# A change to a kernel

A Trainium2 kernel in raw Bass. Each change is traced through the code before it is run; then its result is given, and at the end why.

## The inputs

The reference program's inputs, by name, type and shape:

~~~text
x: float32 [8, 256, 128]
cond_8: float32 [8, 8]
L0_cond_weight: float32 [8, 128, 128]
L0_cond_mask: float32 [128, 128]
L0_cond_bias: float32 [128]
L0_ffn_gate_w: float32 [128, 8]
L0_ffn_Wg: float32 [8, 128, 352]
L0_ffn_Wu: float32 [8, 128, 352]
L0_ffn_Wd: float32 [8, 352, 128]
L0_ffn_Sg: float32 [128, 176]
L0_ffn_Su: float32 [128, 176]
L0_ffn_Sd: float32 [176, 128]
L1_cond_skill_gate: float32 [8, 128, 512]
L1_cond_skill_up: float32 [8, 128, 512]
L1_cond_skill_down: float32 [8, 512, 128]
L1_cond_shared_gate: float32 [128, 512]
L1_cond_shared_up: float32 [128, 512]
L1_cond_shared_down: float32 [512, 128]
L1_ffn_in_proj_w: float32 [384, 128]
L1_ffn_in_proj_b: float32 [384]
L1_ffn_out_proj_w: float32 [128, 128]
L1_ffn_out_proj_b: float32 [128]
L1_ffn_ln1_g: float32 [128]
L1_ffn_ln1_b: float32 [128]
L1_ffn_ln2_g: float32 [128]
L1_ffn_ln2_b: float32 [128]
L1_ffn_wg: float32 [128, 8]
L1_ffn_w1: float32 [8, 128, 512]
L1_ffn_b1: float32 [8, 512]
L1_ffn_w2: float32 [8, 512, 128]
L1_ffn_b2: float32 [8, 128]
~~~

## The kernel

This version passes the check below. Parts that the changes do not touch are left out, as marked.

~~~python
from contextlib import ExitStack
import concourse.bass as bass
from concourse import mybir
import numpy as np
ALU = mybir.AluOpType
ACT = mybir.ActivationFunctionType
AX = mybir.AxisListType
F32 = mybir.dt.float32
F32R = mybir.dt.float32r
F16 = mybir.dt.float16
BF16 = mybir.dt.bfloat16
I32 = mybir.dt.int32
U32 = mybir.dt.uint32
P = 128
B, N, D = 8, 256, 128
T = B * N
NT = T // P
E = 8
# ... lines 19 to 21 left out
F1 = 512
C1 = F1 // P
# ... lines 24 to 29 stand in the diff
BIG = 3.0e38
EPS = 1e-5
SKILL_SCALE = 1.0 / 12.0
BLK = 4
NB = NT // BLK
# ... lines 35 to 42 left out
def shape_constants():
    k = np.arange(P)[:, None]
    m = np.arange(P)[None, :]
    c = np.zeros((P, CONST_W), np.float32)
    def put(name, a):
        c[:, CONST[name][0]:CONST[name][1]] = a
    put("ident", k == m)
    put("iota", m + 0 * k)
    put("before", k < m)
# ... lines 52 to 58 stand in the diff
    put("ones", 1.0)
    put("eye8", np.eye(E).reshape(1, -1) + 0 * k)
    put("own_group", k // E == np.arange(G)[None, :])
    put("repeat8", (k < E) & (m % E == k))
    return c
def block_kernel(nc, xT_d, x_d, cond_d, cw_d, cmask_d, cbias_d, vecs_d, const_d, gate_d, wgu_d, wd_d,
                 sgu_d, sd_d, wexp_d, wsh_d, w1_d, w2_d, b1_d, b2_d, wqkv_d, wo_d, bqkv_d, wg_d, cols1_d, out_d):
    with ExitStack() as ctx:
        def sb(name, shape, dt=F32):
            return ctx.enter_context(nc.sbuf_tensor(name, shape, dt))
        def sem(name):
            return ctx.enter_context(nc.semaphore(name))
        bank = [ctx.enter_context(nc.psum_tensor(f"bank{i}", [P, 512], F32)) for i in range(8)]
# ... lines 72 to 75 left out
        xT = sb("xT", [P, T])
        y_bc = sb("y_bc", [P, B * E])
# ... lines 78 to 85 stand in the diff
        sd = sb("sd", [SC, 2, D])
        wk = [sb(f"wk{k}", [P, 3 * F1]) for k in range(2)]
# ... lines 88 to 91 left out
        wqkv = sb("wqkv", [P, 3 * D])
        wo = sb("wo", [P, D])
        bqkv = sb("bqkv", [P, 3])
        wg = sb("wg", [P, E])
# ... lines 96 to 99 left out
        h0r = sb("h0r", [P, NT, D])
# ... lines 101 to 151 left out
        cols1 = sb("cols1", [P, 2])
        half1 = sb("half1", [P, 2, D])
        x1t = sb("x1t", [P, 2, 2, D])
        gl = acts[:, 0:2]
        hb = acts[:, 2:4]
        zT = xT
        W12 = wbt[:].rearrange("p b d -> p (b d)")
        b1w2 = acts[:, 0:2].rearrange("p a (e d) -> p (a e) d", e=E // 2)
        c_e = sb("c_e", [E, D])
        c_ge = sb("c_ge", [P, D])
# ... lines 162 to 179 stand in the diff
        nrm = batches(prod_flat[:, 0:1024])
        part = prod_flat.rearrange("p (a e d) -> p a e d", a=4, e=E // 2)
# ... lines 182 to 184 left out
        rs1 = sb("rs1", [P, 2, BLK])
# ... lines 186 to 188 left out
        shift1 = sb("shift1", [P, 2, BLK])
        y1T = cw[:, :, :, :].rearrange("p a e d -> p (a e) d")
        lg1 = lg
# ... lines 192 to 199 left out
        sm1 = sb("sm1", [P, 6, G])
        gkT = sb("gkT", [P, P])
# ... lines 202 to 208 stand in the diff
                tiles_ctx.enter_context(nc.sbuf_tensor(name, shape, dt)) for name, shape, dt in (
                    ("wgu", [P, E * 2 * F0], F32), ("wd", [P, E, 3, D], F32), ("sgl", [SC, 2, 512], F32),
                    ("ohhi", [P, 2 * NT, SLOT_TILES], F16), ("xg", [P, 4, D], F32), ("hid", [P, 2, 3 * P], F32),
                    ("ysb", [P, 4, D], F32)))
        with ExitStack() as gemma_ctx:
# ... lines 214 to 217 left out
            x1T_hi, x1T_lo = (gemma_ctx.enter_context(nc.sbuf_tensor(f"x1T_{part}", [P, 2, N], F32R))
                              for part in ("hi", "lo"))
            hb_hi, hb_lo = (gemma_ctx.enter_context(nc.sbuf_tensor(f"hb_{part}", [P, 2, 512], F32R))
# ... lines 221 to 226 stand in the diff
        s_dve = sem("dve_chain")
        s_wb, s_h0p, s_r0p, s_h0, s_h0r, s_h0st, s_lgp = (
            sem(n) for n in ("cond_weights", "h0T_product", "h0_rows_product", "h0T_ready",
                             "h0_rows_ready", "h0_rows_stored", "logits_product"))
        s_ssu, s_sde = sem("shared_up_copied"), sem("shared_down_copied")
        s_pool = sem("pool_chain")
        s_castb, s_taken, s_pre, s_dlt, s_edl, s_onehot, s_tab, s_slots, s_pos = (
            sem(n) for n in ("constants_cast", "taken_ready", "prefix_product", "gap_ready",
                             "gap_exp", "onehots_ready", "slot_table_product", "slots_ready",
                             "positions_ready"))
        s_cd, s_ce, s_cr = sem("cond_gap_ready"), sem("cond_exp"), sem("cond_router_ready")
        s_w12p, s_w12, s_cp, s_c8, s_c2p, s_cge = (
            sem(n) for n in ("w12_product", "w12_ready", "c_product", "c_ready",
                             "c_repeat_product", "c_repeat_ready"))
        s_sgp, s_ssl, s_sact, s_sdp, s_xs = (
            sem(n) for n in ("shared_gu", "shared_silu", "shared_act", "shared_down", "xs_ready"))
        s_hpad = sem("hid_padding")
        s_xg = [sem(f"xg_in{i}") for i in range(4)]
        s_X, s_xe, s_G, s_sl, s_hm, s_H, s_he, s_D, s_ye = (
            sem(n) for n in ("xg_turned", "xgT_ready", "gu_product", "silu_ready", "hid_ready",
                             "hid_turned", "hidT_ready", "down_product", "y_ready"))
        s_yst = [sem(f"y_stored{i}") for i in range(4)]
        s_yg = [sem(f"yg_in{i}") for i in range(2)]
        s_half, s_x1, s_x1st, s_x1p, s_x1T = (
            sem(n) for n in ("x1_half", "x1_ready", "x1_stored", "x1_turned", "x1T_ready"))
        s_x1h = sem("x1_half_rows")
        s_wk = [sem(f"skill_gate_up_in{k}") for k in range(2)]
        s_wd = [sem(f"skill_down_in{k}") for k in range(2)]
        s_whi = [sem(f"gate_up_hi{k}") for k in range(3)]
        s_wlo = [sem(f"gate_up_lo{k}") for k in range(2)]
        s_dhi = [sem(f"down_hi{k}") for k in range(3)]
        s_dlo = [sem(f"down_lo{k}") for k in range(2)]
        s_lo0, s_hhi, s_hlo = sem("first_lo"), sem("gemma_hid_hi"), sem("gemma_hid_lo")
        s_x1lo, s_b1w2, s_words = sem("x1T_lo_ready"), sem("b1_w2_terms"), sem("expert_words")
        s_gu1, s_gl, s_m1, s_dn, s_z = (
# ... lines 262 to 273 stand in the diff
                             "norm2_scaled", "last_final_ready"))
        s_l1, s_gap1, s_e1, s_oh1, s_loc, s_gk, s_gkp, s_gkT, s_bp, s_base = (
            sem(n) for n in ("moe_logits", "moe_gap", "moe_exp", "moe_onehot", "moe_location",
                             "moe_gates", "gates_turned", "gatesT_ready", "bias_product",
                             "base_ready"))
        s_x1g, s_cblk, s_ym, s_fo, s_lgc, s_part, s_psum = (
            sem(n) for n in ("x1_grouped_in", "cblk_ready", "moe_product", "final_ready",
                             "moe_logits_copied", "moe_parts_ready", "moe_parts_summed"))
        s_fsta = sem("out_stored_by_scalar")
        s_fst = [sem(f"out_stored{i}") for i in range(2)]
        group = lambda ap, g: ap[:, P * g:P * g + P]
        block = ctx.enter_context(nc.Block())
        def store_out(engine, batches_of_groups, members, stored):
            for q in batches_of_groups:
                if q < NB - 1:
                    engine.wait_ge(s_fo, q + 1)
                for j in members:
# ... lines 291 to 293 left out
                    engine.dma_start(out_d[:, GN * g:GN * g + GN, :], fin[:, q % 2, j, :]).then_inc(stored[q % 2], 16)
# ... lines 295 to 371 left out
        def _(pool):
            nc.gpsimd.memset(hid[:], 0.0).then_inc(s_hpad, 1)
            pool.wait_ge(s_const, 16)
            nc.gpsimd.tensor_copy(before_b[:], K("before")).then_inc(s_castb, 1)
            nc.gpsimd.tensor_copy(ones_b[:], K("ones")).then_inc(s_castb, 1)
            nc.gpsimd.tensor_copy(ident_b[:], K("ident")).then_inc(s_castb, 1)
            nc.gpsimd.tensor_copy(mask_b[:], K("mask").unsqueeze(1).broadcast_to([P, H, P])).then_inc(s_castb, 1)
# ... lines 379 to 415 left out
            def split_lo(b, k, which, hi, lo, hi_ready, lo_ready):
                pool.wait_ge(hi_ready[k], b + 1)
                nc.gpsimd.tensor_tensor(lo[k][:], wk[k][:, which], hi[k][:].bitcast(F32), ALU.subtract).then_inc(lo_ready[k], 1)
# ... lines 419 to 422 left out
            for b in range(1, B):
                split_lo(b, 1, slice(0, 2 * F1), w_hi, w_lo, s_whi, s_wlo)
                for k in range(2):
                    split_lo(b, k, slice(2 * F1, 3 * F1), d_hi, d_lo, s_dhi, s_dlo)
                if b + 2 < B:
                    gather_results(b + 2)
                for g in range((b - 1) * G // (B - 1), b * G // (B - 1)):
# ... lines 430 to 435 stand in the diff
            def link(ins):
                chain[0] += 1
                ins.then_inc(s_pool, 1)
                pool.wait_ge(s_pool, chain[0])
            def newton_steps(q):
                w, z, v = rs1[:, q % 2], newton[:, q % 2], var_e[:, q % 2]
# ... lines 442 to 446 left out
            def rows(vec):
                return vec.unsqueeze(1).broadcast_to([P, BLK, D])
            def scale_and_shift(q):
# ... lines 450 to 455 stand in the diff
                if q == 0:
                    pool.wait_ge(s_x1g, 16 * B)
                    nc.gpsimd.tensor_tensor(x1g[:], x1g[:], n2_bc.unsqueeze(1).broadcast_to([P, G, D]), ALU.add).then_inc(s_xb, 1)
# ... lines 459 to 477 left out
        def _(act):
            act.wait_ge(s_cond, 80)
            for blk in range(NB):
                act.wait_ge(s_h0p, blk + 1)
                nc.scalar.activation(h0T[:, 512 * blk:512 * blk + 512], bank[blk % 2][:], ACT.Identity,
                                     bias=cbias[:]).then_inc(s_h0, 1)
# ... lines 484 to 530 left out
            def x1T_copy(b, par):
                act.wait_ge(s_x1p, b + 1)
                nc.scalar.activation(x1T_hi[:, par], bank[6 + par][:, 0:N], ACT.Copy).then_inc(s_x1T, 1)
            def split_hi(b, k, raw, first=False):
                act.wait_ge(s_wk[k] if k < 2 else s_wsh, 16 * b + 16)
                if not first:
                    act.wait_ge(s_gu1, b * 6 - 6 + 2 * (k + 1))
                nc.scalar.activation(w_hi[k][:], raw[:, 0:2 * F1], ACT.Copy).then_inc(s_whi[k], 1)
            def gelu(b, hh, ring):
                act.wait_ge(s_gu1, b * 6 + (hh + 1))
                if ring:
                    act.wait_ge(s_m1, b * 6 + (hh - 1))
# ... lines 543 to 550 stand in the diff
                    act.wait_ge(s_dn, b * 6 - 6 + 2 * (k + 1))
                nc.scalar.activation(d_hi[k][:], raw[:, 2 * F1:], ACT.Copy).then_inc(s_dhi[k], 1)
            def hid_hi(b, hh, ring):
                act.wait_ge(s_m1, b * 6 + (hh + 1))
                if ring:
                    act.wait_ge(s_dn, b * 6 + (hh - 1))
                nc.scalar.activation(hb_hi[:, hh % 2], hb[:, hh % 2], ACT.Copy).then_inc(s_hhi, 1)
            def act_row(b, par, first=False, last=False):
                for hh in range(6):
                    if hh == 2 and not first:
                        z_copy(b - 1)
                    if hh > 0:
                        hid_hi(b, hh - 1, not (first and hh <= 2))
                    elif not first:
                        hid_hi(b - 1, 5, True)
                    gelu(b, hh, not (first and hh < 2))
                    if hh < 2 and not first:
                        split_down_hi(b, hh, wk[hh])
                    if hh == 3 and not last:
                        split_hi(b + 1, 0, wk[0])
                    if hh == 4 and not last:
                        x1T_copy(b + 1, 1 - par)
                    if hh == 5 and not last:
                        split_hi(b + 1, 1, wk[1])
            act.wait_ge(s_D, SLOT_TILES)
            for k, raw in enumerate((*wk, wsh)):
                split_hi(0, k, raw, first=True)
                split_down_hi(0, k, raw, first=True)
            nc.scalar.activation(warm[:], cbias[:], ACT.Gelu_apprx_tanh)
            act.wait_ge(s_w12p, 1)
            for i in range(2):
                nc.scalar.activation(W12[:, 512 * i:512 * i + 512], bank[2 + i][:], ACT.Copy).then_inc(s_w12, 1)
            x1T_copy(0, 0)
            act.wait_ge(s_c2p, 1)
            nc.scalar.activation(c_ge[:], bank[5][:, 0:P], ACT.Copy).then_inc(s_cge, 1)
            act_row(0, 0, first=True)
# ... lines 587 to 589 left out
                    act_row(bp * 2 + u, u)
            act_row(B - 2, 0)
            act_row(B - 1, 1, last=True)
            hid_hi(B - 1, 5, True)
# ... lines 594 to 640 stand in the diff
            nc.scalar.activation(gkT[:], bank[3][:, 0:P], ACT.Copy).then_inc(s_gkT, 1)
            def normalise2(q):
# ... lines 643 to 645 left out
                for j in range(BLK):
                    nc.scalar.activation(nrm2[:, q % 2, j], macc[:, q % 2, j], ACT.Identity,
                                         bias=shift1[:, q % 2, j:j + 1], scale=rs1[:, q % 2, j:j + 1]).then_inc(s_nr2, 1)
            def base_copy(blk):
                act.wait_ge(s_bp, blk + 1)
                nc.scalar.activation(base[:, BLK * blk:BLK * blk + BLK],
                                     bank[4 + blk][:].rearrange("p (g d) -> p g d", g=BLK), ACT.Copy).then_inc(s_base, 1)
            base_copy(0)
            act.wait_ge(s_gk, 1)
            for g in range(G):
# ... lines 656 to 658 left out
                for e in range(E // 2):
                    nc.scalar.activation(part[:, g % 4, e], bank[2 * (g % 4) + 1][:, D * e:D * e + D], ACT.Copy,
                                         scale=gk[:, g, E // 2 + e:E // 2 + e + 1]).then_inc(s_part, 1)
# ... lines 662 to 671 left out
        def _(pe):
            ident = K("ident")
            mm = nc.tensor.matmul
# ... lines 675 to 680 left out
            def keep_warm(count, target, source):
                for _ in range(count):
                    mm(target[:], source[:, 0:P], source[:, 0:BLK * P], start=True, stop=True)
            mask_flat = mask_b[:].rearrange("p h k -> p (h k)")
# ... lines 685 to 855 left out
            def gemma_down(b, hh, first):
# ... lines 857 to 862 left out
                for c in range(2):
# ... lines 864 to 866 left out
                    mm(o, d_hi[k][:, a:a + P], hb_hi[:, hh % 2, n], start=(hh == 0 and c == 0), stop=False,
                       skip_group_check=True)
# ... lines 869 to 884 left out
            mm(bank[5][:, 0:D], K("repeat8")[0:E], c_e[:], start=True, stop=True).then_inc(s_c2p, 1)
            pe.wait_ge(s_w12, 2)
            pe_row(0, 0, first=True)
# ... lines 888 to 892 left out
            pe_row(B - 1, 1, last=True)
            gemma_down(B - 1, 4, False)
# ... lines 895 to 905 stand in the diff
                              start=True, stop=True)
                last.then_inc(s_qkp, 1)
                for j in range(BLK):
# ... lines 909 to 991 stand in the diff
                   skip_group_check=True)
            pe.wait_ge(s_oh1, 1)
            flat = lambda t: t[:].rearrange("p g e -> p (g e)")
            mm(bank[2][:, 0:P], rowm["row_before"][:], flat(tsum_b), start=True, stop=False)
            mm(bank[2][:, 0:P], rowm["row_same"][:], flat(exb), start=False, stop=False)
            mm(bank[2][:, 0:P], rowm["row_same_before"][:], flat(oh1b), start=False, stop=True).then_inc(s_loc, 1)
            keep_warm(3, bank[3], mask_flat)
            pe.wait_ge(s_gk, 1)
            pe.transpose(bank[3][:, 0:P], flat(gk), ident).then_inc(s_gkp, 1)
            pe.wait_ge(s_gkT, 1)
            pe.wait_ge(s_cblk, 1)
            for blk in range(NB):
                for j in range(BLK):
                    last = mm(bank[4 + blk][:, P * j:P * j + P], gkT[:], cblk[:, BLK * blk + j], start=False, stop=True,
                              skip_group_check=True)
# ... lines 1007 to 1017 left out
        def _(dve):
            v = nc.vector
            chain = [0]
            def link(ins):
                chain[0] += 1
                ins.then_inc(s_dve, 1)
                dve.wait_ge(s_dve, chain[0])
            def row(ap, n):
                return ap.unsqueeze(1).broadcast_to([P, n, ap.shape[-1]])
            def col(ap, n=E):
                return ap.unsqueeze(2).broadcast_to([P, ap.shape[-1], n])
# ... lines 1029 to 1035 left out
            def row_stats(src, q):
                for j in range(BLK):
                    chain[0] += 1
                    v.bn_stats(st1[:, q % 2, j], src[:, q % 2, j]).then_inc(s_dve, 1)
                return chain[0]
            def row_moments(q, stats):
                dve.wait_ge(s_dve, stats)
                for j in range(BLK):
                    ins = v.bn_aggr(mv1[:, q % 2, j], st1[:, q % 2, j])
                link(ins)
                chain[0] += 1
                v.tensor_scalar(var_e[:, q % 2], mv1[:, q % 2, :, 1], EPS, None, ALU.add).then_inc(s_dve, 1)
                return chain[0]
            def first_guess(q, variances):
                dve.wait_ge(s_dve, variances)
                w = rs1[:, q % 2]
                link(v.tensor_scalar(w.bitcast(I32), var_e[:, q % 2].bitcast(I32), 1, None, ALU.logical_shift_right))
                return v.tensor_scalar(w.bitcast(I32), w.bitcast(I32), -1.0, float(0x5f3759df), ALU.mult, ALU.add)
            def moments(src, q):
                return first_guess(q, row_moments(q, row_stats(src, q)))
            def last_normalise(src, out, q):
                w, z, h = rs1[:, q % 2], newton[:, q % 2], half_var[:, q % 2]
                link(v.tensor_scalar(h, var_e[:, q % 2], -0.5, None, ALU.mult))
                for _ in range(3):
                    link(v.tensor_tensor(z, w, w, ALU.mult))
                    link(v.tensor_tensor(z, z, h, ALU.mult))
                    link(v.scalar_tensor_tensor(out=w, in0=z, scalar=1.5, in1=w, op0=ALU.add, op1=ALU.mult))
                for j in range(BLK):
                    ins = v.tensor_scalar(out[:, q % 2, j], src[:, q % 2, j], mv1[:, q % 2, j, 0:1],
                                          rs1[:, q % 2, j:j + 1], ALU.subtract, ALU.mult)
                return ins
# ... lines 1067 to 1289 left out
            for k, raw in enumerate((*wk, wsh)):
                split_lo(0, k, raw, s_lo0)
                dve.wait_ge(s_dhi[k], 1)
                v.tensor_tensor(d_lo[k][:], raw[:, 2 * F1:], d_hi[k][:].bitcast(F32), ALU.subtract).then_inc(s_lo0, 1)
# ... lines 1294 to 1303 left out
            dve_row(B - 2, 0, 64 * (B // 2), B - 2)
            dve_row(B - 1, 1, None, None, last=True)
# ... lines 1306 to 1371 stand in the diff
            dve.wait_ge(s_e1, 1)
            first_max(e1[:], G, sm1[:, 1], sm1[:, 2], oh1[:], Q[:])
# ... lines 1374 to 1380 left out
            dve.sem_inc(s_oh1, 1)
# ... lines 1382 to 1389 left out
            v.tensor_tensor(gk[:], oh1[:], col(sm1[:, 4]), ALU.mult).then_inc(s_gk, 1)
# ... lines 1391 to 1428 left out
def kernel(**a):
# ... lines 1430 to 1439 left out
    def gemma(gate, up, down):
        d = np.moveaxis(down.reshape(-1, C1, P, D), 2, 1).reshape(-1, P, C1 * D)
        return np.concatenate([gate.reshape(-1, D, F1), up.reshape(-1, D, F1), d], axis=2)
    c = {k[3:]: v for k, v in a.items() if k.startswith("L1_")}
    ins = {
        "xT": x.T,
        "x_rows": x,
        "cond": a["cond_8"],
# ... lines 1448 to 1454 stand in the diff
        "wgu": np.moveaxis(np.concatenate([a["L0_ffn_Wg"], a["L0_ffn_Wu"]], axis=2), 1, 0).reshape(D, E * 2 * F0),
        "wd": wd,
        "sgu": np.concatenate([a["L0_ffn_Sg"], a["L0_ffn_Su"]], axis=1),
# ... lines 1458 to 1480 left out
~~~

## The check

Each version is built for the chip and then run in the instruction-level simulator with its race detector on. The run must end, and the outputs must be finite and agree with the reference within bounds. A version can fail by a data race, a semaphore race, a deadlock, NaN or inf, wrong values, a read of memory that it has not written, or a refusal by the build. The simulator fills memory that was never written with NaN and refuses most reads of bytes that still belong to an earlier tile.

## Change 1, to the kernel above

~~~diff
--- before.py
+++ after.py
@@ -24,6 +24,7 @@
 C2 = 512 // P
 H, HD = 4, 32
 G, GN = 16, 16
+SUB, SN = 4, 4
 CAP = T // E
 SLOT_TILES = 2 * T // P + E - 1
 ROUNDS = -(-SLOT_TILES // 4)
@@ -52,7 +53,7 @@
     put("row_before", k // GN < m // GN)
     put("row_same", k // GN == m // GN)
     put("row_same_before", (k // GN == m // GN) & (k < m))
-    put("mask", np.where((k - m) % GN == 0, 0.0, -1.0e30))
+    put("mask", np.where((k - m) % SN == 0, 0.0, -1.0e30))
     put("token", k + P * np.arange(NT)[None, :])
     put("tile_start", P * np.arange(SLOT_TILES)[None, :] + 0 * k)
     put("restart", (np.arange(E * G)[None, :] % G != 0) + 0 * k)
@@ -78,8 +79,8 @@
         cw = sb("cw", [P, 2, E, P])
         cmask = sb("cmask", [P, P])
         cbias = sb("cbias", [P, 1])
-        vecs = sb("vecs", [P, 5, P])
-        cbias_bc, bv_bc, bo_bc, g2_bc, n2_bc = (vecs[:, i, :] for i in range(5))
+        vecs = sb("vecs", [P, 4, P])
+        cbias_bc, bo_bc, g2_bc, n2_bc = (vecs[:, i, :] for i in range(4))
         const = sb("const", [P, CONST_W])
         gate_w = sb("gate_w", [P, E])
         sgu = sb("sgu", [P, 2 * FS])
@@ -162,18 +163,16 @@
         qT = h0T
         bq_s = sb("bq_s", [P, 1])
         kz = w12in[:, :, :, :, :].rearrange("p a e c d -> p (a e c d)").rearrange(
-            "p (g h k) -> p g h k", g=G, h=H)
+            "p (g s h k) -> p g s h k", g=G, s=SUB, h=H)
         mask_b = sb("mask_b", [P, H, P], BF16)
         ident_b = sb("ident_b", [P, P], BF16)
-        nmax = sb("nmax", [P, 2, H])
-        pr = gl.rearrange("p a (h k) -> p a h k", h=H)
-        den = sb("den", [P, 2, H])
-        rden = sb("rden", [P, 2, H])
-        prT = hb
+        smax = sb("smax", [P, 2, BLK * H])
+        pr = gl.rearrange("p a (j k) -> p a j k", k=HD)
+        den = sb("den", [P, 2, BLK * H])
+        rden = sb("rden", [P, 2, BLK * H])
         vv = xs
         def batches(buffer):
             return buffer.rearrange("p (a j d) -> p a j d", a=2, j=BLK)
-        att = batches(wk[0][:, 0:1024])
         attT = wk[1][:, 0:1024].rearrange("p (a n) -> p a n", a=2)
         res = batches(wsh[:, 0:1024])
         prod_flat = prod[:].rearrange("p a e d -> p (a e d)")
@@ -202,7 +201,7 @@
         base = xs
         macc = batches(acts[:, 0:2].rearrange("p a n -> p (a n)"))
         fin = batches(acts[:, 2:4].rearrange("p a n -> p (a n)"))
-        nrm2 = att
+        nrm2 = batches(wk[0][:, 0:1024])
         nrg2 = batches(wk[1][:, 0:1024])
         with ExitStack() as tiles_ctx:
             wgu, wd, sgl, ohhi, xg, hid, ysb = (
@@ -221,6 +220,7 @@
                             for part in ("hi", "lo"))
         x1g = sb("x1g", [P, G, D])
         cblk = sb("cblk", [P, G, D])
+        pz = sb("pz", [P, 2, BLK * H, P])
         s_xT, s_cond, s_const, s_gate, s_sh, s_exp0, s_fold, s_wsh, s_attw = (
             sem(n) for n in ("xT_in", "cond_in", "const_in", "gate_in", "shared_in", "experts_in",
                              "fold_in", "gemma_shared_in", "attention_in"))
@@ -262,12 +262,11 @@
             sem(n) for n in ("gemma_gu", "gelu_ready", "gemma_hid", "gemma_down", "z_ready"))
         s_kz0, s_bq, s_qkp, s_qk, s_kk, s_ka = (
             sem(n) for n in ("kz_zeroed", "bq_scaled", "qk_product", "q_ready", "keys_ready_vector", "keys_ready_scalar"))
-        s_S, s_V, s_nm, s_vv, s_pr, s_rd, s_PT, s_pe, s_O, s_att = (
-            sem(n) for n in ("scores_product", "v_product", "score_max", "v_ready", "probs_ready",
-                             "rden_ready", "probs_turned", "probsT_ready", "o_product", "att_ready"))
-        s_AT, s_ae, s_Y, s_res, s_YT, s_yT = (
-            sem(n) for n in ("att_turned", "attT_ready", "proj_product", "residual_ready",
-                             "y1_turned", "y1T_ready"))
+        s_S, s_V, s_shift, s_vv, s_exp, s_rd, s_pn, s_pz0, s_pz, s_O = (
+            sem(n) for n in ("scores_product", "v_product", "scores_shifted", "v_ready", "probs_exp",
+                             "rden_ready", "probs_scaled", "probs_blocks_zeroed", "probs_turned", "o_product"))
+        s_ae, s_Y, s_res, s_YT, s_yT = (
+            sem(n) for n in ("attT_ready", "proj_product", "residual_ready", "y1_turned", "y1T_ready"))
         s_seed, s_rs1, s_nr1, s_nr1v, s_xb, s_acc, s_seed2, s_rs2, s_nr2, s_fov = (
             sem(n) for n in ("norm1_seed", "norm1_scale_ready", "norm1_scaled", "norm1_last_scaled",
                              "x1_plus_bias", "moe_accumulated", "norm2_seed", "norm2_scale_ready",
@@ -430,6 +429,8 @@
                     nc.gpsimd.memset(kz[:, g], 0.0).then_inc(s_kz0, 1)
             pool.wait_ge(s_cge, 1)
             pool.wait_ge(s_dn, 6 * B)
+            for par in range(2):
+                nc.gpsimd.memset(pz[:, par], 0.0).then_inc(s_pz0, 1)
             nc.gpsimd.tensor_tensor(cblk[:], c_ge[:].unsqueeze(1).broadcast_to([P, G, D]),
                                     K("own_group").unsqueeze(2).broadcast_to([P, G, D]), ALU.mult).then_inc(s_cblk, 1)
             chain = [0]
@@ -450,6 +451,11 @@
                 newton_steps(q)
                 link(nc.gpsimd.tensor_tensor(shift1[:, q % 2], mv1[:, q % 2, :, 0], rs1[:, q % 2], ALU.mult))
                 return nc.gpsimd.tensor_scalar(shift1[:, q % 2], shift1[:, q % 2], -1.0, None, ALU.mult)
+            for blk in range(NB):
+                pool.wait_ge(s_rd, blk + 1)
+                t = pr[:, blk % 2]
+                nc.gpsimd.tensor_tensor(t, t, rden[:, blk % 2].unsqueeze(2).broadcast_to([P, BLK * H, HD]),
+                                        ALU.mult).then_inc(s_pn, 1)
             for q in range(NB - 1):
                 pool.wait_ge(s_seed, q + 1)
                 scale_and_shift(q).then_inc(s_rs1, 1)
@@ -543,8 +549,8 @@
                 nc.scalar.activation(gl[:, hh % 2], bank[hh % 2][:], ACT.Gelu_apprx_tanh).then_inc(s_gl, 1)
             def z_copy(b):
                 act.wait_ge(s_dn, b * 6 + 6)
-                nc.scalar.activation(zT[:].rearrange("p (g l n) -> p g l n", g=G, l=B)[:, :, bass.ds(b, 1), :].rearrange("p g a n -> p g (a n)"),
-                                     bank[4][:, 0:N].rearrange("p (g n) -> p g n", g=G), ACT.Copy).then_inc(s_z, 1)
+                nc.scalar.activation(zT[:].rearrange("p (s l n) -> p s l n", s=G * SUB, l=B)[:, :, bass.ds(b, 1), :].rearrange("p s a n -> p s (a n)"),
+                                     bank[4][:, 0:N].rearrange("p (s n) -> p s n", n=SN), ACT.Copy).then_inc(s_z, 1)
             def split_down_hi(b, k, raw, first=False):
                 act.wait_ge(s_wd[k] if k < 2 else s_wsh, 16 * b + 16)
                 if not first:
@@ -594,47 +600,61 @@
             z_copy(B - 1)
             act.wait_ge(s_attw, 80)
             act.wait_ge(s_bq, 1)
-            for blk in range(NB):
+            def qkv_out(blk):
+                c = slice(512 * blk, 512 * blk + 512)
                 act.wait_ge(s_qkp, blk + 1)
-                nc.scalar.activation(qT[:, 512 * blk:512 * blk + 512], bank[2 * (blk % 2)][:], ACT.Identity,
+                nc.scalar.activation(qT[:, c], bank[2 * (blk % 2)][:], ACT.Identity,
                                      bias=bq_s[:], scale=HD ** -0.5).then_inc(s_qk, 1)
                 act.wait_ge(s_kz0, G)
                 for h in range(2):
                     a = HD * h
                     nc.scalar.activation(
-                        kz[a:a + HD, BLK * blk:BLK * blk + BLK, h, :],
-                        bank[2 * (blk % 2) + 1][a:a + HD, :].rearrange("p (g k) -> p g k", g=BLK),
+                        kz[a:a + HD, BLK * blk:BLK * blk + BLK, :, h, :].rearrange("p g s k -> p (g s) k"),
+                        bank[2 * (blk % 2) + 1][a:a + HD, :].rearrange("p (t k) -> p t k", k=HD),
                         ACT.Identity, bias=bqkv[a:a + HD, 1:2]).then_inc(s_ka, 1)
-            for i in range(G + 10):
-                if i < G:
-                    act.wait_ge(s_nm, i + 1)
-                    if i >= 2:
-                        act.wait_ge(s_PT, i - 1)
-                        act.wait_ge(s_rd, i - 1)
-                    for h in range(H):
-                        nc.scalar.activation(pr[:, i % 2, h], bank[i % 2][:, P * h:P * h + P], ACT.Exp,
-                                             bias=nmax[:, i % 2, h:h + 1],
-                                             accum_out=den[:, i % 2, h:h + 1]).then_inc(s_pr, 1)
-                if i % BLK == 2 and i >= 6 and (i - 6) // BLK < NB:
-                    q = (i - 6) // BLK
-                    act.wait_ge(s_AT, q + 1)
-                    if q >= 2:
-                        act.wait_ge(s_Y, q - 1)
-                    nc.scalar.activation(attT[:, q % 2], bank[5][:], ACT.Copy).then_inc(s_ae, 1)
-                if i % BLK == 3 and i >= 11:
-                    q = (i - 11) // BLK
-                    if q < NB - 1:
-                        act.wait_ge(s_rs1, q + 1)
-                    if q >= 2:
-                        act.wait_ge(s_YT, q - 1)
-                    for j in range(BLK if q < NB - 1 else 0):
-                        nc.scalar.activation(nrm[:, q % 2, j], res[:, q % 2, j], ACT.Identity,
-                                             bias=shift1[:, q % 2, j:j + 1], scale=rs1[:, q % 2, j:j + 1]).then_inc(s_nr1, 1)
-                if i % BLK == 0 and i >= 12:
-                    q = (i - 12) // BLK
-                    act.wait_ge(s_YT, q + 1)
-                    nc.scalar.activation(y1T[:, BLK * q:BLK * q + BLK], bank[7][:].rearrange("p (g k) -> p g k", g=BLK),
-                                         ACT.Identity, bias=cols1[:, 1:2], scale=cols1[:, 0:1]).then_inc(s_yT, 1)
+                act.wait_ge(s_V, blk + 1)
+                nc.scalar.activation(vv[:, BLK * blk:BLK * blk + BLK],
+                                     bank[4 + blk % 2][:].rearrange("p (t d) -> p t d", t=BLK), ACT.Copy).then_inc(s_vv, 1)
+            def exponent(blk):
+                act.wait_ge(s_shift, blk + 1)
+                t = pr[:, blk % 2].rearrange("p j k -> p (j k)")
+                nc.scalar.activation(t, t, ACT.Exp).then_inc(s_exp, 1)
+            def values_out(blk):
+                act.wait_ge(s_O, blk + 1)
+                if blk >= 2:
+                    act.wait_ge(s_Y, blk - 1)
+                nc.scalar.activation(attT[:, blk % 2], bank[2 + blk % 2][:], ACT.Identity,
+                                     bias=bqkv[:, 2:3]).then_inc(s_ae, 1)
+            def normalise1(q):
+                act.wait_ge(s_rs1, q + 1)
+                if q >= 2:
+                    act.wait_ge(s_YT, q - 1)
+                for j in range(BLK):
+                    nc.scalar.activation(nrm[:, q % 2, j], res[:, q % 2, j], ACT.Identity,
+                                         bias=shift1[:, q % 2, j:j + 1], scale=rs1[:, q % 2, j:j + 1]).then_inc(s_nr1, 1)
+            def y1T_out(q):
+                act.wait_ge(s_YT, q + 1)
+                nc.scalar.activation(y1T[:, BLK * q:BLK * q + BLK], bank[6 + q % 2][:].rearrange("p (g k) -> p g k", g=BLK),
+                                     ACT.Identity, bias=cols1[:, 1:2], scale=cols1[:, 0:1]).then_inc(s_yT, 1)
+            qkv_out(0)
+            qkv_out(1)
+            exponent(0)
+            qkv_out(2)
+            exponent(1)
+            qkv_out(3)
+            values_out(0)
+            exponent(2)
+            values_out(1)
+            exponent(3)
+            normalise1(0)
+            values_out(2)
+            y1T_out(0)
+            normalise1(1)
+            values_out(3)
+            y1T_out(1)
+            normalise1(2)
+            y1T_out(2)
+            y1T_out(3)
             act.wait_ge(s_gap1, 1)
             nc.scalar.activation(e1[:], t8[:], ACT.Exp).then_inc(s_e1, 1)
             act.wait_ge(s_gkp, 1)
@@ -895,11 +915,11 @@
             gemma_down(B - 1, 5, False)
             pe.wait_ge(s_attw, 80)
             pe.wait_ge(s_z, B)
-            for blk in range(NB):
+            def qkv(blk):
                 if blk >= 2:
                     pe.wait_ge(s_qk, blk - 1)
+                    pe.wait_ge(s_ka, 2 * (blk - 1))
                     pe.wait_ge(s_kk, 2 * (blk - 1))
-                    pe.wait_ge(s_ka, 2 * (blk - 1))
                     pe.wait_ge(s_vv, blk - 1)
                 for i in range(2):
                     last = mm(bank[2 * (blk % 2) + i][:], wqkv[:, D * i:D * i + D], zT[:, 512 * blk:512 * blk + 512],
@@ -909,83 +929,102 @@
                     last = mm(bank[4 + blk % 2][:, P * j:P * j + P], group(zT, BLK * blk + j), wqkv[:, 2 * D:3 * D],
                               start=True, stop=True)
                 last.then_inc(s_V, 1)
-            pe.wait_ge(s_qk, NB)
-            pe.wait_ge(s_kk, 2 * NB)
-            pe.wait_ge(s_ka, 2 * NB)
-            pe.wait_ge(s_vv, NB)
-            for i in range(G + 10):
-                g = i
-                if g < G:
-                    if g >= 2:
-                        pe.wait_ge(s_pr, H * (g - 1))
-                    mm(bank[g % 2][:], group(qT, g), kz[:, g].rearrange("p h k -> p (h k)"), start=True, stop=False)
-                    mm(bank[g % 2][:], ident_b[:], mask_b[:].rearrange("p h k -> p (h k)"),
-                       start=False, stop=True).then_inc(s_S, 1)
-                g = i - 1
-                if 0 <= g < G:
-                    pe.wait_ge(s_pr, H * (g + 1))
-                    if g >= 2:
-                        pe.wait_ge(s_pe, g - 1)
+            score_bank = [bank[i] for i in (6, 7, 0, 1)]
+            def scores(blk):
+                pe.wait_ge(s_qk, blk + 1)
+                pe.wait_ge(s_ka, 2 * (blk + 1))
+                pe.wait_ge(s_kk, 2 * (blk + 1))
+                if blk == 2:
+                    pe.wait_ge(s_qk, NB - 1)
+                mm(score_bank[blk][:], ident_b[:], mask_flat, start=True, stop=False, skip_group_check=True)
+                for j in range(BLK):
+                    g = BLK * blk + j
+                    for s in range(SUB):
+                        a = HD * s
+                        last = mm(score_bank[blk][a:a + HD, P * j:P * j + P], qT[:, P * g + a:P * g + a + HD],
+                                  kz[:, g, s].rearrange("p h k -> p (h k)"), start=False, stop=True, skip_group_check=True)
+                last.then_inc(s_S, 1)
+            def values(blk):
+                pe.wait_ge(s_pz, SUB * (blk + 1))
+                pe.wait_ge(s_vv, blk + 1)
+                if blk < 2:
+                    pe.wait_ge(s_ka, 2 * NB)
+                    pe.wait_ge(s_kk, 2 * NB)
+                if blk >= 2:
+                    pe.wait_ge(s_ae, blk - 1)
+                for j in range(BLK):
+                    g = BLK * blk + j
                     for h in range(H):
-                        last = pe.transpose(bank[2 + g % 2][:, P * h:P * h + P], pr[:, g % 2, h], ident)
-                    last.then_inc(s_PT, 1)
-                g = i - 2
-                if 0 <= g < G:
-                    pe.wait_ge(s_pe, g + 1)
-                    if g >= 1:
-                        pe.wait_ge(s_att, g)
-                    for h in range(H):
-                        last = mm(bank[4][:, HD * h:HD * h + HD], prT[:, g % 2, P * h:P * h + P], vv[:, g, HD * h:HD * h + HD],
-                                  start=True, stop=True)
-                    last.then_inc(s_O, 1)
-                if i % BLK == 2 and i >= 6 and (i - 6) // BLK < NB:
-                    q = (i - 6) // BLK
-                    pe.wait_ge(s_att, BLK * (q + 1))
-                    if q >= 1:
-                        pe.wait_ge(s_ae, q)
-                    for j in range(BLK):
-                        last = pe.transpose(bank[5][:, P * j:P * j + P], att[:, q % 2, j], ident)
-                    last.then_inc(s_AT, 1)
-                if i % BLK == 3 and i >= 7 and (i - 7) // BLK < NB:
-                    q = (i - 7) // BLK
-                    if q >= 1:
-                        pe.wait_ge(s_res, q)
-                    for j in range(BLK):
-                        mm(bank[6][:, P * j:P * j + P], group(zT, BLK * q + j), ident, start=(j == 0), stop=False,
-                           skip_group_check=True)
-                    if q == NB - 1:
-                        keep_warm(2, bank[0], mask_flat)
-                    pe.wait_ge(s_ae, q + 1)
-                    for j in range(BLK):
-                        last = mm(bank[6][:, P * j:P * j + P], attT[:, q % 2, P * j:P * j + P], wo[:], start=False,
-                                  stop=True, skip_group_check=True)
-                    last.then_inc(s_Y, 1)
-                if i % BLK == 0 and i >= 12:
-                    q = (i - 12) // BLK
-                    if q < NB - 1:
-                        pe.wait_ge(s_nr1, BLK * (q + 1))
-                    else:
-                        keep_warm(12, bank[0], mask_flat)
-                        pe.wait_ge(s_nr1v, 1)
-                    if q >= 1:
-                        pe.wait_ge(s_lgc, q)
-                    for j in range(BLK):
-                        last = pe.transpose(bank[7][:, P * j:P * j + P], nrm[:, q % 2, j], ident)
-                    last.then_inc(s_YT, 1)
-                if i % BLK == 1 and i >= 13:
-                    q = (i - 13) // BLK
-                    if q == NB - 1:
-                        keep_warm(3, bank[0], mask_flat)
-                    pe.wait_ge(s_yT, q + 1)
-                    for g in range(BLK * q, BLK * q + BLK):
-                        last = mm(bank[7][:, E * (g % BLK):E * (g % BLK) + E], y1T[:, g], wg[:], start=True, stop=True)
-                    last.then_inc(s_l1, 1)
+                        a = HD * h
+                        last = mm(bank[2 + blk % 2][a:a + HD, P * j:P * j + P], vv[:, g, a:a + HD],
+                                  pz[:, blk % 2, H * j + h], start=True, stop=True)
+                last.then_inc(s_O, 1)
+            def by_row(ap):
+                return ap.rearrange("p (s l n) -> p l s n", s=SUB, l=B)
+            def project(q):
+                if q < 2:
+                    pe.wait_ge(s_vv, NB)
+                if q >= 2:
+                    pe.wait_ge(s_res, q - 1)
+                for j in range(BLK):
+                    mm(bank[4 + q % 2][:, P * j:P * j + P], by_row(group(zT, BLK * q + j)), ident, start=(j == 0), stop=False,
+                       skip_group_check=True)
+                pe.wait_ge(s_ae, q + 1)
+                for j in range(BLK):
+                    last = mm(bank[4 + q % 2][:, P * j:P * j + P], by_row(attT[:, q % 2, P * j:P * j + P]), wo[:], start=False,
+                              stop=True, skip_group_check=True)
+                last.then_inc(s_Y, 1)
+            def turn_y(q):
+                if q < NB - 1:
+                    pe.wait_ge(s_nr1, BLK * (q + 1))
+                else:
+                    keep_warm(8, bank[2], mask_flat)
+                    pe.wait_ge(s_nr1v, 1)
+                if q >= 2:
+                    pe.wait_ge(s_lgc, q - 1)
+                for j in range(BLK):
+                    last = pe.transpose(bank[6 + q % 2][:, P * j:P * j + P], nrm[:, q % 2, j], ident)
+                last.then_inc(s_YT, 1)
+            def router(q):
+                if q == NB - 1:
+                    keep_warm(3, bank[2], mask_flat)
+                pe.wait_ge(s_yT, q + 1)
+                for g in range(BLK * q, BLK * q + BLK):
+                    last = mm(bank[6 + q % 2][:, E * (g % BLK):E * (g % BLK) + E], y1T[:, g], wg[:], start=True, stop=True)
+                last.then_inc(s_l1, 1)
+            qkv(0)
+            qkv(1)
+            scores(0)
+            qkv(2)
+            scores(1)
+            qkv(3)
+            scores(2)
+            scores(3)
+            values(0)
+            project(0)
+            values(1)
+            project(1)
+            turn_y(0)
+            values(2)
+            project(2)
+            router(0)
+            turn_y(1)
+            values(3)
+            project(3)
+            router(1)
+            turn_y(2)
+            router(2)
+            turn_y(3)
+            router(3)
             def moe_product(g):
                 for i in range(2):
                     last = mm(bank[2 * (g % 4) + i][:], y1T[:, g], W12[:, 512 * i:512 * i + 512], start=True, stop=True)
                 last.then_inc(s_ym, 1)
             moe_product(0)
             for g in range(G):
+                if g == 0:
+                    pe.wait_ge(s_res, NB)
+                    pe.wait_ge(s_lgc, NB - 1)
                 if g == G - BLK:
                     pe.wait_ge(s_lgc, NB)
                 mm(bank[4 + g // BLK][:, P * (g % BLK):P * (g % BLK) + P], y1T[:, g], ident, start=(g % BLK == 0), stop=False,
@@ -1306,66 +1345,75 @@
             hid_lo(B - 1, 5, True)
             dve.wait_ge(s_attw, 80)
             v.tensor_scalar(bq_s[:], bqkv[:, 0:1], HD ** -0.5, None, ALU.mult).then_inc(s_bq, 1)
-            for blk in range(NB):
+            def keys_out(blk):
                 dve.wait_ge(s_qkp, blk + 1)
                 dve.wait_ge(s_kz0, G)
                 for h in range(2, 4):
                     a = HD * h
                     v.tensor_scalar(
-                        kz[a:a + HD, BLK * blk:BLK * blk + BLK, h, :],
-                        bank[2 * (blk % 2) + 1][a:a + HD, :].rearrange("p (g k) -> p g k", g=BLK),
+                        kz[a:a + HD, BLK * blk:BLK * blk + BLK, :, h, :].rearrange("p g s k -> p (g s) k"),
+                        bank[2 * (blk % 2) + 1][a:a + HD, :].rearrange("p (t k) -> p t k", k=HD),
                         bqkv[a:a + HD, 1:2], None, ALU.add).then_inc(s_kk, 1)
-                dve.wait_ge(s_V, blk + 1)
-                v.tensor_tensor(vv[:, BLK * blk:BLK * blk + BLK], bank[4 + blk % 2][:].rearrange("p (t d) -> p t d", t=BLK),
-                                row(bv_bc, BLK), ALU.add).then_inc(s_vv, 1)
-            for i in range(G + 10):
-                g = i
-                if g < G:
-                    dve.wait_ge(s_S, g + 1)
-                    if g >= 2:
-                        dve.wait_ge(s_pr, H * (g - 1))
-                    v.tensor_reduce(nmax[:, g % 2], bank[g % 2][:].rearrange("p (h k) -> p h k", h=H), AX.X, ALU.max,
-                                    negate=True).then_inc(s_nm, 1)
-                g = i - 1
-                if 0 <= g < G:
-                    dve.wait_ge(s_pr, H * (g + 1))
-                    if g >= 2:
-                        dve.wait_ge(s_att, g - 1)
-                    v.reciprocal(rden[:, g % 2], den[:, g % 2]).then_inc(s_rd, 1)
-                    dve.wait_ge(s_PT, g + 1)
-                    if g >= 2:
-                        dve.wait_ge(s_O, g - 1)
-                    v.tensor_copy(prT[:, g % 2], bank[2 + g % 2][:]).then_inc(s_pe, 1)
-                if i % BLK == 0 and 8 <= i < G + BLK:
-                    stats = row_stats(res, (i - 8) // BLK)
-                g = i - 2
-                if 0 <= g < G:
-                    dve.wait_ge(s_O, g + 1)
-                    dve.wait_ge(s_rd, g + 1)
-                    if g >= 2 * BLK:
-                        dve.wait_ge(s_AT, g // BLK - 1)
-                    v.tensor_tensor(att[:, (g // BLK) % 2, g % BLK].rearrange("p (h d) -> p h d", h=H),
-                                    bank[4][:, 0:P].rearrange("p (h d) -> p h d", h=H),
-                                    col(rden[:, g % 2], HD), ALU.mult).then_inc(s_att, 1)
-                if i % BLK == 0 and 8 <= i < G + BLK:
-                    variances = row_moments((i - 8) // BLK, stats)
-                    first_guess((i - 8) // BLK, variances).then_inc(s_seed, 1)
-                if i % BLK == 3 and i >= 7 and (i - 7) // BLK < NB:
-                    q = (i - 7) // BLK
-                    dve.wait_ge(s_Y, q + 1)
-                    if q >= 2:
-                        dve.wait_ge(s_nr1, BLK * (q - 1))
-                    link(v.tensor_tensor(res[:, q % 2], bank[6][:].rearrange("p (g d) -> p g d", g=BLK),
-                                         row(bo_bc, BLK), ALU.add))
-                    dve.sem_inc(s_res, 1)
-                    if q == NB - 1:
-                        link(moments(res, q))
-                        last_normalise(res, nrm, q).then_inc(s_nr1v, 1)
-                if i % BLK == 1 and i >= 13:
-                    q = (i - 13) // BLK
-                    dve.wait_ge(s_l1, q + 1)
-                    v.tensor_copy(lg1[:, BLK * q:BLK * q + BLK], bank[7][:, 0:BLK * E].rearrange(
-                        "p (g e) -> p g e", g=BLK)).then_inc(s_lgc, 1)
+            score_bank = [bank[i] for i in (6, 7, 0, 1)]
+            def shift_scores(blk):
+                dve.wait_ge(s_S, blk + 1)
+                scored = score_bank[blk][:].rearrange("p (j k) -> p j k", k=HD)
+                link(v.tensor_reduce(smax[:, blk % 2], scored, AX.X, ALU.max))
+                if blk >= 2:
+                    dve.wait_ge(s_pz, SUB * (blk - 1))
+                v.tensor_tensor(pr[:, blk % 2], scored, col(smax[:, blk % 2], HD), ALU.subtract).then_inc(s_shift, 1)
+            def denominators(blk):
+                dve.wait_ge(s_exp, blk + 1)
+                link(v.tensor_reduce(den[:, blk % 2], pr[:, blk % 2], AX.X, ALU.add))
+                v.reciprocal(rden[:, blk % 2], den[:, blk % 2]).then_inc(s_rd, 1)
+            def turn_probs(blk):
+                dve.wait_ge(s_pn, blk + 1)
+                dve.wait_ge(s_pz0, 2)
+                if blk >= 2:
+                    dve.wait_ge(s_O, blk - 1)
+                for s in range(SUB):
+                    a = HD * s
+                    v.transpose(pz[a:a + HD, blk % 2, :, a:a + HD], pr[a:a + HD, blk % 2]).then_inc(s_pz, 1)
+            def residual(q):
+                dve.wait_ge(s_Y, q + 1)
+                if q >= 2:
+                    dve.wait_ge(s_nr1, BLK * (q - 1))
+                link(v.tensor_tensor(res[:, q % 2], bank[4 + q % 2][:].rearrange("p (g d) -> p g d", g=BLK),
+                                     row(bo_bc, BLK), ALU.add))
+                dve.sem_inc(s_res, 1)
+                if q < NB - 1:
+                    moments(res, q).then_inc(s_seed, 1)
+                else:
+                    link(moments(res, q))
+                    last_normalise(res, nrm, q).then_inc(s_nr1v, 1)
+            def logits_out(q):
+                dve.wait_ge(s_l1, q + 1)
+                v.tensor_copy(lg1[:, BLK * q:BLK * q + BLK], bank[6 + q % 2][:, 0:BLK * E].rearrange(
+                    "p (g e) -> p g e", g=BLK)).then_inc(s_lgc, 1)
+            keys_out(0)
+            keys_out(1)
+            shift_scores(0)
+            keys_out(2)
+            denominators(0)
+            shift_scores(1)
+            keys_out(3)
+            turn_probs(0)
+            denominators(1)
+            shift_scores(2)
+            turn_probs(1)
+            denominators(2)
+            shift_scores(3)
+            turn_probs(2)
+            denominators(3)
+            residual(0)
+            turn_probs(3)
+            residual(1)
+            residual(2)
+            logits_out(0)
+            logits_out(1)
+            residual(3)
+            logits_out(2)
+            logits_out(3)
             dve.wait_ge(s_lgc, NB)
             link(v.tensor_reduce(sm1[:, 0], lg1[:], AX.X, ALU.max))
             v.tensor_tensor(t8[:], lg1[:], col(sm1[:, 0]), ALU.subtract).then_inc(s_gap1, 1)
@@ -1448,7 +1496,7 @@
         "cw": a["L0_cond_weight"].transpose(2, 0, 1),
         "cmask": a["L0_cond_mask"].T,
         "cbias": a["L0_cond_bias"].reshape(D, 1),
-        "vecs": np.stack([a["L0_cond_bias"], c["ffn_in_proj_b"][2 * D:], c["ffn_out_proj_b"], c["ffn_ln2_g"],
+        "vecs": np.stack([a["L0_cond_bias"], c["ffn_out_proj_b"], c["ffn_ln2_g"],
                           c["ffn_ln2_b"]]),
         "consts": shape_constants(),
         "gate_w": a["L0_ffn_gate_w"],
~~~

### Trace

1. Hunks in order.
 - Constants: `SUB, SN = 4, 4`; mask uses `% SN`.
 - `vecs` goes from 5 to 4 rows, on chip and on the host.
 - `kz` becomes `p g s h k`. `nmax`, `prT` and `att` go. `smax`, `den`, `rden` are [P,2,16]; `pr` is [P,2,16,32] over `gl`; `nrm2` names wk[0] directly.
 - New `pz` [P,2,16,128], and new semaphores `s_shift, s_exp, s_pn, s_pz0, s_pz`.
 - Pool: memset of `pz`, then four multiplies of `pr` by `rden`.
 - ACT: `z_copy` layout, `qkv_out`, `exponent`, `values_out`, `normalise1`, `y1T_out`.
 - PE: `scores` into banks 6,7,0,1; `values` into 2,3; `project` into 4,5; `turn_y` and `router` into 6,7; two waits before the base sums.
 - DVE: `keys_out` through `logits_out`.

2. Layout. Column of zT = 32*s + 4*l + n, with 64 values of s. Source token 4*s+n lies in group s//4, so group g still owns columns 128g..128g+127. Inside a 32-block, tokens with equal n differ by multiples of 4; the old pairs differed by 16. Does `% SN` suit a bank column h*32+k? 32 is a multiple of 4, so yes, and the mask repeats over j. `by_row` yields rows l*16+s*4+n, the old (l, n16) row order, so residual and routing keep their rows. The lhsT there has steps 4, 32, 1 over 8*4*4 = 128 elements, three free dimensions.

3. Scores. `kz[:, g, s]` is [128, 4*32], with head h nonzero only in rows 32h..32h+31 after the zeroing (s_kz0 = 16 is awaited by both writers). The `(g s)` merge holds: s step 128, g step 512. Size is 16*4*4*32 = 8192, as 16*4*128 was. Output is `score_bank[blk][a:a+HD, ...]`, M = 32, a in 0,32,64,96. The Trainium skill's tensor-engine page allows those four column tiles, with the output's start partition giving the column. Does a start wipe another partial sum? Only the mask matmul has `start=True`; it covers all 512 columns and 128 partitions, and each later block adds once. It closes.

4. Softmax. `tensor_reduce` to smax is linked, then the subtract reads PSUM once and smax from SBUF, so only one operand is PSUM. Masked entries are near -1e30 and Exp gives 0; the maximum gives 1, so den >= 1. ACT works in place after s_shift; DVE sums after s_exp; the reduce is linked before `reciprocal`, whose s_rd lets Pool write `pr`. Pool touches SBUF only. DVE transposes after s_pn. For blk=2, `dve.wait_ge(s_pz, SUB * (blk - 1))` waits 4, all of turn_probs(0); blk=3 waits 8. The rewrites of smax, den and rden come after waits that imply the earlier readers. No race on these bytes.

5. `pz`. Size is 2*16*128*4 = 16 KiB, after x1g and cblk at 8 KiB each: 32 KiB following the closed scopes. The visible gemma buffers exceed that: x1T 4 KiB, hb 8, w_hi 12, d_hi 6, plus w_lo and d_lo. Can the memset hit bytes still read? `pool.wait_ge(s_dn, 6 * B)` is the last gemma product, and PE matmuls complete in program order, so those operands have been consumed. Does DVE write a diagonal block before zeroing? `dve.wait_ge(s_pz0, 2)` orders it. Transposes write only [a:a+32, :, a:a+32], so off-diagonal zeros persist over both reuses. The DVE transpose works in independent 32x32 blocks, which is what [32,16,32] needs; input and output start in the same quadrant. Reuse at blk=2 waits s_O >= 1, at blk=3 s_O >= 2.

6. Values. out[d, q] sums vv[k, d]*pz[k, q], where pz holds prob(q, k) in the right 32-block. Each output is a single start/stop matmul, so cleared bits in a shared bank do no harm. Probabilities sum to 1, so moving the value bias to `bias=bqkv[:, 2:3]` is equal. The line that loads bqkv is left out, but column 1 serves as the key bias and column 0 as the query bias, so column 2 fits. `vv` is now written by ACT into xs; s_V follows s_z = 8, hence every x1 computation that consumed xs.

7. Banks 0–3. qkv(2) waits s_qk 1, s_ka 2, s_kk 2, s_vv 1. scores(2) into bank 0 waits s_qk 3, the reader of qkv(2). scores(3) into bank 1 waits s_ka 8 and s_kk 8. values(0) into bank 2 follows scores(3), which waited s_qk 4. values(2) waits s_ae 1, values(3) s_ae 2. `keep_warm(8, bank[2], ...)` follows project(3), which saw s_ae 4.

8. Banks 4–7. project(0) and project(1) wait s_vv 4; project(2) and (3) wait s_res 1 and 2. Bank 6: turn_y(0) waits s_nr1, which descends from residual(0), after all shift_scores on DVE. turn_y(2) waits s_lgc 1, turn_y(3) s_lgc 2; each router waits s_yT before overwriting. For base, bank 4 and 5 get s_res 4, bank 6 s_lgc 3, bank 7 s_lgc 4 at g = 12. All ordered.

9. Reuse in the normalisation. residual(2) waits s_nr1 4, which implies Pool and ACT finished with mv1, var_e, rs1 of parity 0; residual(3) waits 8. residual(3) writes nrm[:, 1], read by turn_y(1): does anything order it? `logits_out(1)` waits s_l1 2, router(1), behind turn_y(1) on PE. attT reuse: `act.wait_ge(s_Y, blk - 1)`.

10. Deadlock walk. exponent(0) needs scores(0), which needs only qkv_out(0) and keys_out(0). qkv(3) needs s_qk 2, s_kk 4, s_vv 2, all present. exponent(2) sits behind values_out(0), needing values(0): s_pz 4 from turn_probs(0), and s_ka 8 from qkv_out(3), earlier on ACT. exponent(3) needs shift_scores(3), after denominators(2), after exponent(2). turn_probs(3) needs s_pn 4 from s_rd 4. residual(2) needs project(2), behind turn_y(0), whose normalise1(0) needs Pool after its fourth multiply; available. ACT values_out(3) follows normalise1(1), which needs seed 2 from residual(1), before residual(2). turn_y(2) needs s_lgc 1, after residual(2): present. residual(3) needs project(3), behind values(3), s_ae 4 and s_res 2. No cycle.

11. Remaining: the load of `vecs` and later readers of `acts` are in lines left out. Four unpacked names match four host rows, and no removed semaphore appears in a printed remaining line. The Trainium skill does not say how the builder treats a three-free-dimension stationary operand or a strided 3-D DVE transpose.

12. Forecast: no fault is met on any printed path. The riskiest new access is the DVE write of `pz` over former gemma bytes, closed by `pool.wait_ge(s_dn, 6 * B)` together with s_pz0. The residual risk is a build refusal of the transpose or stationary operand form. A pass is expected.

Verdict before the run: it passes the check (chance of passing: 77 in 100).

### Result

The version was refused by the build.

~~~text
AssertionError: matmul: the stationary operand (lhsT) lowers to [[2048, 128], [4, 8], [32, 4], [1, 4]], which must be a [K, M] pattern with exactly one free dimension (got 4 dims including the partition dim); slice or rearrange lhsT so its free dims merge (the compiler back end: "RHS AP can only have one free dimension")
  line 1526, in kernel: block_kernel(nc, *args)
  line 691, in block_kernel: @block.tensor
  line 1004, in _: project(0)
  line 970, in project: mm(bank[4 + q % 2][:, P * j:P * j + P], by_row(group(zT, BLK * q + j)), ident, start=(j == 0), stop=False,
~~~

## Trying a fix

The build refuses the lhsT of the first product in `project(0)`. Its pattern is partition step 2048 with count 128, then [4, 8], [32, 4], [1, 4]: the l, s, n dimensions of `by_row(group(zT, BLK * q + j))`. Steps 4, 32 and 1 cannot merge, yet a stationary operand may have one free dimension. The change added `by_row` to restore row l*16+s*4+n from column s*32+l*4+n; the `attT` product repeats the slip. This repair uses plain 128-column slices there and restores row order before `y1T` becomes a stationary operand. Printed work on `res` and `nrm` treats partitions independently, so order may wait until `y1T_out`. Permuting only `attT` would leave `zT` wrong. Copying one group at a time limits ACT to three free dimensions, hence four `s_yT` increments per block.

~~~diff
--- before.py
+++ after.py
@@ -635,6 +635,8 @@
             def y1T_out(q):
                 act.wait_ge(s_YT, q + 1)
-                nc.scalar.activation(y1T[:, BLK * q:BLK * q + BLK], bank[6 + q % 2][:].rearrange("p (g k) -> p g k", g=BLK),
-                                     ACT.Identity, bias=cols1[:, 1:2], scale=cols1[:, 0:1]).then_inc(s_yT, 1)
+                for j in range(BLK):
+                    nc.scalar.activation(y1T[:, BLK * q + j].rearrange("p (l s n) -> p s l n", l=B, s=SUB),
+                                         bank[6 + q % 2][:, P * j:P * j + P].rearrange("p (s l n) -> p s l n", s=SUB, l=B),
+                                         ACT.Identity, bias=cols1[:, 1:2], scale=cols1[:, 0:1]).then_inc(s_yT, 1)
             qkv_out(0)
             qkv_out(1)
@@ -960,6 +962,4 @@
                                   pz[:, blk % 2, H * j + h], start=True, stop=True)
                 last.then_inc(s_O, 1)
-            def by_row(ap):
-                return ap.rearrange("p (s l n) -> p l s n", s=SUB, l=B)
             def project(q):
                 if q < 2:
@@ -968,9 +968,9 @@
                     pe.wait_ge(s_res, q - 1)
                 for j in range(BLK):
-                    mm(bank[4 + q % 2][:, P * j:P * j + P], by_row(group(zT, BLK * q + j)), ident, start=(j == 0), stop=False,
+                    mm(bank[4 + q % 2][:, P * j:P * j + P], group(zT, BLK * q + j), ident, start=(j == 0), stop=False,
                        skip_group_check=True)
                 pe.wait_ge(s_ae, q + 1)
                 for j in range(BLK):
-                    last = mm(bank[4 + q % 2][:, P * j:P * j + P], by_row(attT[:, q % 2, P * j:P * j + P]), wo[:], start=False,
+                    last = mm(bank[4 + q % 2][:, P * j:P * j + P], attT[:, q % 2, P * j:P * j + P], wo[:], start=False,
                               stop=True, skip_group_check=True)
                 last.then_inc(s_Y, 1)
@@ -989,5 +989,5 @@
                 if q == NB - 1:
                     keep_warm(3, bank[2], mask_flat)
-                pe.wait_ge(s_yT, q + 1)
+                pe.wait_ge(s_yT, BLK * (q + 1))
                 for g in range(BLK * q, BLK * q + BLK):
                     last = mm(bank[6 + q % 2][:, E * (g % BLK):E * (g % BLK) + E], y1T[:, g], wg[:], start=True, stop=True)
~~~

Both stationary slices become contiguous, and each `y1T` group is back in row order before the router and base products. `router` waits for 4, 8, 12 and 16 increments, matching four copies per block, and no buffer grows. New risks are the three-free-dimension ACT write and a left-out reader of `res`, `nrm` or `s_yT`. A second fault hidden by the refusal, such as the DVE transpose form, weighs more. A pass is likelier than not. Chance of passing: 76 in 100.

The patched version passed the check.

The run confirms that plain 128-column slices satisfy the build and that restoring row order in `y1T_out` gives correct values; the patched version was not run on a chip. Its race detector found nothing wrong with four `s_yT` increments per block. The patch cures the fault for the check and keeps the change's plan. It gives up the single ACT copy per block: 16 copies replace 4. No printed place remains to mend.

## Why change 1 failed

The rule, for a matmul without a DoubleRow `perf_mode`, comes from the message: its stationary operand may have exactly one free dimension, so its columns must form a single run with one step. A permutation whose dimensions do not merge cannot stand there.

Before the change, the columns of each group in `zT` lay in (l, n) order with 16 tokens per row, which was already the row order. Plain `group(zT, ...)` and plain slices of `attT` therefore gave correct rows without any permutation.

On a chip. The build refuses this version, so no program exists and nothing reaches a chip.

The trace in hindsight. Step 2 went wrong. It wrote that the lhsT "has steps 4, 32, 1 over 8*4*4 = 128 elements, three free dimensions", which is the refused pattern, and passed on with the row order as its only concern. Step 11 left open how the builder treats such an operand, and step 12 named a refusal of "the transpose or stationary operand form" only as residual risk. The forecast of a pass rested on the build accepting that form.

The printed code gave a warning: the stationary operands in the printed PE code before the change, such as `group(qT, g)`, `y1T[:, g]` and `attT[:, q % 2, P * j:P * j + P]`, are one run of columns, and `by_row` was the first to break that.

The DVE transpose, paired with it as a risk, stands unchanged in the patched version and passed, in line with step 5's note on independent 32x32 blocks.

To carry over. When a change permutes a matmul's stationary operand, write out its [step, count] pairs and check that the free dimensions merge into one. If they do not, move the permutation to a place that accepts it, such as the access pattern of a copy that comes before or after the product.
